# A change to a kernel

A Trainium2 kernel in raw Bass. Each change is traced through the code before it is run; then its result is given, and at the end why.

## The inputs

From the reference program:

~~~python
kernel_name = 'mk_adaln_ffn_d1_seqx_r8_603a12'
~~~

The reference program's inputs, by name, type and shape:

~~~text
x: float32 [128, 32, 512]
cond_128: float32 [128, 128]
L0_cond_W0: float32 [128, 128]
L0_cond_b0: float32 [128]
L0_cond_W1: float32 [128, 128]
L0_cond_b1: float32 [128]
L0_cond_W2: float32 [128, 8]
L0_cond_b2: float32 [8]
L0_cond_weight: float32 [8, 32, 32, 1]
L0_cond_bias_k: float32 [8, 32]
L0_ffn_w_gate: float32 [1376, 512]
L0_ffn_w_up: float32 [1376, 512]
L0_ffn_w_down: float32 [512, 1376]
~~~

## The kernel

This version passes the check below.

~~~python
import concourse.bass as bass
from concourse import mybir
from contextlib import ExitStack
P = 128
GROUP = 32
B, C, D = 128, 32, 512
BT = P // C
TILES = B // BT
K = 8
OQ = P // (BT * K)
F = 1376
FG = F // GROUP
SLICES = [16, 16, 11]
OFF = [0, 512, 1024]
DG = D // GROUP
DC = D // P
FC = (F + P - 1) // P
FP = FC * P
ROWS = (F + P - 1) // P
LAST = F - (ROWS - 1) * P
EXP16 = 0x7F80
MIN16 = 27 << 7
BIAS16 = 7 << 7
QMAX = 240.0
def adaln_mx_ffn(nc, x, cond, W0, b0, W1, b1, W2, b2, cw, cb, wg, wu, wd, out):
    f32, bf16, f8 = mybir.dt.float32, mybir.dt.bfloat16, mybir.dt.float8e4
    i32, i16 = mybir.dt.int32, mybir.dt.int16
    ALU, ACT, AX = mybir.AluOpType, mybir.ActivationFunctionType, mybir.AxisListType
    x_rows = x.rearrange("(t b) c d -> (b c) t d", b=BT)
    out_rows = out.rearrange("(t b) c d -> (b c) t d", b=BT)
    with ExitStack() as ctx:
        def sb(name, shape, dt):
            return ctx.enter_context(nc.sbuf_tensor(name, shape, dt))
        def pb(name, shape, dt):
            return ctx.enter_context(nc.psum_tensor(name, shape, dt))
        def sem(name):
            return ctx.enter_context(nc.semaphore(name))
        X = sb("X", [P, TILES * D], f32)
        wgT = sb("wgT", [P, DC, F], bf16)
        wuT = sb("wuT", [P, DC, F], bf16)
        wdT = sb("wdT", [P, FC, D], bf16)
        RING = 6
        wnat = sb("wnat", [P, RING, 2, D], f32)
        dnat = sb("dnat", [P, DC, F], f32)
        wq8 = sb("wq8", [P, F], f8)
        wq16 = sb("wq16", [P, F], bf16)
        wd16 = sb("wd16", [P, FP], bf16)
        wmax = sb("wmax", [P, FG], f32)
        wexp = sb("wexp", [P, FG], i16)
        wsc = sb("wsc", [P, 3, FG], bf16)
        winv = sb("winv", [P, FG], f32)
        identf = sb("identf", [P, P], f32)
        ident = sb("ident", [P, P], bf16)
        bdmask = sb("bdmask", [P, BT, C], f32)
        pick_t = sb("pick_t", [P, TILES], f32)
        pick_b = sb("pick_b", [P, BT], f32)
        condn = sb("condn", [P, P], f32)
        condT = sb("condT", [P, P], f32)
        w0s = sb("w0s", [P, P], f32)
        w1s = sb("w1s", [P, P], f32)
        w2s = sb("w2s", [P, K], f32)
        b0c = sb("b0c", [P, 1], f32)
        b1c = sb("b1c", [P, 1], f32)
        b2r = sb("b2r", [P, K], f32)
        h0T = sb("h0T", [P, P], f32)
        h1T = sb("h1T", [P, P], f32)
        logit = sb("logit", [P, K], f32)
        lmax = sb("lmax", [P, 1], f32)
        eatt = sb("eatt", [P, K], f32)
        esum = sb("esum", [P, 1], f32)
        erec = sb("erec", [P, 1], f32)
        att = sb("att", [P, K], f32)
        attm = sb("attm", [P, OQ, BT, K], f32)
        attR = sb("attR", [P, OQ, TILES], f32)
        cwbd = sb("cwbd", [P, C // OQ, P], f32)
        cbbd = sb("cbbd", [BT * K, P], f32)
        aggT = sb("aggT", [P, TILES, C], f32)
        abias = sb("abias", [P, TILES], f32)
        bd = sb("bd", [P, BT, C], f32)
        c32 = sb("c32", [P, D], f32)
        xmax = sb("xmax", [P, DG], f32)
        xexp = sb("xexp", [P, DG], i16)
        xsc = sb("xsc", [P, DG], bf16)
        xinv = sb("xinv", [P, DG], f32)
        xq8 = sb("xq8", [P, D], f8)
        xq16 = sb("xq16", [P, D], bf16)
        xd16 = sb("xd16", [P, D], bf16)
        xT = sb("xT", [P, 2, DC, P], bf16)
        h32 = sb("h32", [P, 2, F], f32)
        hmax = sb("hmax", [P, FG], f32)
        hexp = sb("hexp", [P, FG], i16)
        hsc = sb("hsc", [P, 2, FG], bf16)
        hinv = sb("hinv", [P, FG], f32)
        hq8 = sb("hq8", [P, F], f8)
        hq16 = sb("hq16", [P, F], bf16)
        hd16 = sb("hd16", [P, FP], bf16)
        hT = sb("hT", [P, 2, FC, P], bf16)
        yo = sb("yo", [P, 2, D], f32)
        G = [pb(f"G{n}", [P, 512], f32) for n in range(2)]
        U = [pb(f"U{n}", [P, 512], f32) for n in range(2)]
        Y = pb("Y", [P, 512], f32)
        CP = pb("CP", [P, 512], f32)
        TA = pb("TA", [P, 1024], bf16)
        GB = G[0][:, :].bitcast(bf16)
        AGG, AGG_AT = 2, 5
        x_first, x_second, x_rest = sem("x_first"), sem("x_second"), sem("x_rest")
        cond_in, cwb_in = sem("cond_in"), sem("cwb_in")
        mlp_in = [sem(f"mlp_in{n}") for n in range(3)]
        w_in = [sem(f"w_in{n}") for n in range(RING)]
        d_in = [sem(f"d_in{n}") for n in range(4)]
        pool_c = sem("pool_c")
        logit_r = sem("logit_r")
        dve_c = sem("dve_c")
        act_c = sem("act_c")
        pe_c = sem("pe_c")
        wmax_r, wexp_r, wsc_r, winv_r = sem("wmax_r"), sem("wexp_r"), sem("wsc_r"), sem("winv_r")
        wa_r, wconv_r, wclamp_r, wq_r, wt_r, wt_out = (sem(n) for n in (
            "wa_r", "wconv_r", "wclamp_r", "wq_r", "wt_r", "wt_out"))
        wdt_r = sem("wdt_r")
        gu_r = sem("gu_r")
        silu_r = sem("silu_r")
        mul_r = sem("mul_r")
        hmax_r = sem("hmax_r")
        hexp_r, hsc_r, hinv_r = sem("hexp_r"), sem("hsc_r"), sem("hinv_r")
        ha_r = sem("ha_r")
        hconv_r, hclamp_r = sem("hconv_r"), sem("hclamp_r")
        hq_r = sem("hq_r")
        ht_r = sem("ht_r")
        y_r, y_out, yo_r = sem("y_r"), sem("y_out"), sem("yo_r")
        bd_r, c_r, c_out = sem("bd_r"), sem("c_r"), sem("c_out")
        xmax_r, xexp_r, xsc_r, xinv_r = sem("xmax_r"), sem("xexp_r"), sem("xsc_r"), sem("xinv_r")
        xa_r, xconv_r, xclamp_r, xq_r = sem("xa_r"), sem("xconv_r"), sem("xclamp_r"), sem("xq_r")
        xt_r = sem("xt_r")
        hclamp_go, xclamp_go, hconv_go, xconv_go, sp_go = (sem(n) for n in (
            "hclamp_go", "xclamp_go", "hconv_go", "xconv_go", "sp_go"))
        stored = [sem(f"stored{n}") for n in range(2)]
        block = ctx.enter_context(nc.Block())
        def gj(ap, g):
            return ap.rearrange("p (g j) -> p g j", g=g)
        def jg(ap, g):
            return ap.rearrange("p (j g) -> p g j", g=g)
        def per_group(ap, g):
            return ap.unsqueeze(2).broadcast_to([P, g, GROUP])
        def wide(ap):
            return ap[:, 0:1024].rearrange("p (s j g) -> p s j g", s=2, g=16)
        def wide_scale(ap):
            return ap[:, 0:32].rearrange("p (s g) -> p s g", s=2).unsqueeze(2).broadcast_to([P, 2, GROUP, 16])
        def tail(ap):
            return ap[:, 1024:F].rearrange("p (j g) -> p j g", g=SLICES[2])
        def tail_scale(ap):
            return ap[:, 32:FG].unsqueeze(1).broadcast_to([P, GROUP, SLICES[2]])
        def wide_groups(ap):
            return ap[:, 0:1024].rearrange("p (s j g) -> p s g j", s=2, g=16)
        def wide_natural(ap):
            return ap[:, 0:1024].rearrange("p (s g j) -> p s g j", s=2, g=16)
        def upper(ap):
            return ap.bitcast(i16).rearrange("p (n two) -> p n two", two=2)[:, :, 1]
        def pairs(n):
            return n + max(0, n - ROWS)
        class At:
            def __init__(self, base, reg=None):
                self.base, self.reg, self.par = base, reg, base % 2
            def lin(self, k, c):
                v = k * self.base + c
                return v if self.reg is None else self.reg * (2 * k) + v
            def has(self, d):
                return self.reg is not None or 0 <= self.base + d < TILES
        def wait(eng, s, at, k, c):
            if at.reg is not None or k * at.base + c > 0:
                eng.wait_ge(s, at.lin(k, c))
        def pass_waits(eng, s):
            eng.sem_inc(s, 1)
        START = (0, 1, 2, "logits", 3, "softmax", 4, "spread", 5, 6, 7, "aggregate", At(-3), 8)
        MIDDLE = START + (9, At(-2), 10, At(-1), 11, 12)
        SP_ORDER = MIDDLE + (13, 14, At(0), 15, At(1), 16, At(2))
        PE_ORDER = MIDDLE + (At(0), At(1), At(2))
        ACT_ORDER = MIDDLE + ("convert 12", "convert 13", At(0), "convert 14", At(1), At(2))
        POOL_ORDER = MIDDLE + (13, 14, At(0), At(1), At(2))
        DVE_ORDER = START + (9, At(-2), 10, "round -2", At(-1), 11, "round -1", 12, 13, 14, At(0), 15, At(1), 16,
                             At(2))
        def prologue(weights, events, step, order):
            events["mlp"]()
            for item in order:
                if isinstance(item, str) and item in events:
                    events[item]()
                elif isinstance(item, int):
                    weights(item)
                elif isinstance(item, At):
                    step(item)
        nothing = {name: lambda: None for name in ("mlp", "logits", "softmax", "spread", "aggregate")}
        def run(eng, step):
            step(At(3))
            with eng.Fori(0, (TILES - 8) // 2) as r:
                for u in range(2):
                    step(At(4 + u, r))
            for i in range(TILES - 4, TILES + 3):
                step(At(i))
        def scales(dve, mx, ex, sc, inv, mx_r, mx_n, ex_r, sc_r, inv_r, used_r, used_n, at, k):
            def exponent():
                wait(dve, mx_r, at, *mx_n)
                dve.tensor_scalar(ex, upper(mx), EXP16, None, ALU.bitwise_and).then_inc(ex_r, 1)
            def scale():
                wait(dve, ex_r, at, 1, k)
                dve.tensor_scalar(sc.bitcast(i16), ex, float(MIN16), float(-BIAS16), ALU.max, ALU.add).then_inc(sc_r, 1)
            def inverse():
                wait(dve, sc_r, at, 1, k)
                wait(dve, used_r, at, *used_n)
                dve.tensor_scalar(inv.bitcast(i32), sc.bitcast(i16), -65536.0, float(254 << 23),
                                  ALU.mult, ALU.add).then_inc(inv_r, 1)
            return exponent, scale, inverse
        @block.sync
        def _(sp):
            def load_rows(r):
                n = P if r < ROWS - 1 else LAST
                if r >= RING:
                    sp.wait_ge(wclamp_r, r - RING + 1)
                for m, w in enumerate((wg, wu)):
                    sp.dma_start(wnat[0:n, r % RING, m, :], w[r * P:r * P + n, :]).then_inc(w_in[r % RING], 16)
            def load_experts(bl):
                for q in range(OQ):
                    r = (q * BT + bl) * K
                    sp.dma_start(cwbd[r:r + K, :, C * bl:C * bl + C],
                                 cw[:, q * C // OQ:(q + 1) * C // OQ, :]).then_inc(cwb_in, 16)
                sp.dma_start(cbbd[K * bl:K * bl + K, C * bl:C * bl + C], cb).then_inc(cwb_in, 16)
            load_rows(0)
            sp.dma_start(w1s[:, :], W1).then_inc(mlp_in[1], 16)
            sp.dma_start(b1c[:, :], b1.rearrange("(p a) -> p a", a=1)).then_inc(mlp_in[1], 16)
            load_rows(1)
            sp.dma_start(w2s[:, :], W2).then_inc(mlp_in[2], 16)
            sp.dma_start(b2r[:, :], b2.rearrange("(a k) -> a k", a=1).broadcast_to([P, K])).then_inc(mlp_in[2], 16)
            for r in range(2, RING):
                load_rows(r)
            sp.wait_ge(pool_c, 8)
            for bl in range(BT):
                load_experts(bl)
                if bl == BT - 2:
                    load_rows(RING)
            sp.dma_start(X[:, 0:4 * D].rearrange("p (t d) -> p t d", d=D), x_rows[:, 0:4, :]).then_inc(x_first, 16)
            for r in range(RING + 1, ROWS):
                load_rows(r)
            for n in range(DC):
                sp.dma_start(dnat[:, n, :], wd[n * P:(n + 1) * P, :]).then_inc(d_in[n], 16)
            for n in range(4, TILES, 4):
                sp.dma_start(X[:, n * D:(n + 4) * D].rearrange("p (t d) -> p t d", d=D),
                             x_rows[:, n:n + 4, :]).then_inc(x_second if n == 4 else x_rest, 16)
            def weights(n):
                if n - 2 >= ROWS:
                    sp.wait_ge(wq_r, pairs(n - 1))
                    c = (n - 2 - ROWS) * P
                    sp.dma_start_transpose(wdT[:, :, c:c + P], wd16[:, :]).then_inc(wdt_r, 16)
            def step(at):
                if at.has(1):
                    slot = (at.par + 1) % 2
                    wait(sp, xq_r, at, 1, 2)
                    pass_waits(sp, sp_go)
                    wait(sp, gu_r, at, 3, 0)
                    pass_waits(sp, sp_go)
                    sp.dma_start_transpose(xT[:, slot, :, :], xd16[:, :]).then_inc(xt_r, 16)
                if at.has(-1):
                    slot = (at.par + 1) % 2
                    if at.base == 1:
                        sp.wait_ge(pool_c, 14)
                    wait(sp, hq_r, at, 2, 0)
                    pass_waits(sp, sp_go)
                    wait(sp, y_r, at, 1, -2)
                    pass_waits(sp, sp_go)
                    sp.dma_start_transpose(hT[:, slot, :, :], hd16[:, :]).then_inc(ht_r, 16)
                if at.has(-3):
                    wait(sp, yo_r, at, 1, -2)
                    slot = (at.par + 1) % 2
                    sp.dma_start(out_rows[:, bass.ds(at.lin(1, -3), 1), :],
                                 yo[:, slot:slot + 1, :]).then_inc(stored[slot], 16)
            prologue(weights, nothing, step, SP_ORDER)
            run(sp, step)
            for n in range(2):
                sp.wait_ge(stored[n], 16 * (TILES // 2 + 1))
        @block.gpsimd
        def _(pool):
            pool.memset(wd16[:, F:FP], 0.0).then_inc(pool_c, 1)
            pool.memset(identf[:, :], 0.0).then_inc(pool_c, 1)
            pool.memset(ident[:, :], 0.0).then_inc(pool_c, 1)
            pool.wait_ge(pool_c, 3)
            pool.affine_select(out=identf[:, :], in_=identf[:, :], compare_op=ALU.not_equal, fill=1.0,
                               base=0, pattern=[[-1, P]], channel_multiplier=1).then_inc(pool_c, 1)
            pool.affine_select(out=ident[:, :], in_=ident[:, :], compare_op=ALU.not_equal, fill=1.0,
                               base=0, pattern=[[-1, P]], channel_multiplier=1).then_inc(pool_c, 1)
            pool.memset(cwbd[:, :, :], 0.0).then_inc(pool_c, 1)
            pool.memset(attR[:, :, :], 0.0).then_inc(pool_c, 1)
            pool.memset(cbbd[:, :], 0.0).then_inc(pool_c, 1)
            pool.memset(bdmask[:, :, :], 0.0).then_inc(pool_c, 1)
            pool.wait_ge(pool_c, 9)
            for bl in range(BT):
                pool.memset(bdmask[C * bl:C * bl + C, bl, :], 1.0).then_inc(pool_c, 1)
                pool.wait_ge(pool_c, 10 + bl)
            pool.memset(hd16[:, F:FP], 0.0).then_inc(pool_c, 1)
            def weights(n):
                if n >= ROWS + 4:
                    return
                pool.wait_ge(winv_r, n + 1)
                if n < ROWS:
                    v, g = wnat[:, n % RING, :, :].rearrange("p m (g j) -> p (m g) j", j=GROUP), 2 * DG
                else:
                    v, g = gj(dnat[:, n - ROWS, :], FG), FG
                pool.tensor_tensor(v, v, per_group(winv[:, 0:g], g), ALU.mult).then_inc(wa_r, 1)
            def step(at):
                if at.has(3):
                    if at.base == -3:
                        pool.wait_ge(dve_c, 11 + OQ)
                        pool.wait_ge(pool_c, 13)
                    wait(pool, c_r, at, 1, 3)
                    pool.tensor_tensor(bd[:, :, :], aggT[:, bass.ds(at.lin(1, 3), 1), :].broadcast_to([P, BT, C]),
                                       bdmask[:, :, :], ALU.mult).then_inc(bd_r, 1)
                if at.has(-1):
                    wait(pool, hinv_r, at, 1, 0)
                    h = h32[:, (at.par + 1) % 2, :]
                    pool.tensor_tensor(wide(h), wide(h), wide_scale(hinv[:, :]), ALU.mult).then_inc(ha_r, 1)
                    pool.tensor_tensor(tail(h), tail(h), tail_scale(hinv[:, :]), ALU.mult).then_inc(ha_r, 1)
                if at.has(2):
                    wait(pool, xinv_r, at, 1, 3)
                    v = gj(c32[:, :], DG)
                    pool.tensor_tensor(v, v, per_group(xinv[:, :], DG), ALU.mult).then_inc(xa_r, 1)
                if at.has(-3):
                    wait(pool, y_out, at, 1, -2)
                    slot = (at.par + 1) % 2
                    pool.tensor_tensor(yo[:, slot, :], yo[:, slot, :], X[:, bass.ds(at.lin(D, -3 * D), D)],
                                       ALU.add).then_inc(yo_r, 1)
            prologue(weights, nothing, step, POOL_ORDER)
            run(pool, step)
        @block.scalar
        def _(act):
            act.dma_start(condn[:, :], cond).then_inc(cond_in, 16)
            act.dma_start(w0s[:, :], W0).then_inc(mlp_in[0], 16)
            act.dma_start(b0c[:, :], b0.rearrange("(p a) -> p a", a=1)).then_inc(mlp_in[0], 16)
            def mlp():
                act.wait_ge(pe_c, 2)
                act.activation(h0T[:, :], Y[:, 0:P], ACT.Gelu, bias=b0c[:, 0:1]).then_inc(act_c, 1)
                act.wait_ge(pe_c, 3)
                act.activation(h1T[:, :], Y[:, 0:P], ACT.Gelu, bias=b1c[:, 0:1]).then_inc(act_c, 1)
            def logits():
                act.wait_ge(dve_c, 5)
                act.activation(eatt[:, :], logit[:, :], ACT.Exp, accum_out=esum[:, 0:1]).then_inc(act_c, 1)
            def convert(n):
                width = 2 * D if n < ROWS else F
                act.wait_ge(wclamp_r, pairs(n + 1))
                if n:
                    act.wait_ge(wq_r, pairs(n))
                act.activation(wq16[:, 0:width], wq8[:, 0:width], ACT.Copy).then_inc(wconv_r, 1)
            def weights(n):
                if n >= 1:
                    convert(n - 1)
                if n >= 2:
                    rows_out(n - 2)
            def rows_out(r):
                s = min(r // 4, 2)
                g, g0 = SLICES[s], 4 * r - OFF[s] // GROUP
                ng = min(4, g - g0)
                for m, (bank, wT) in enumerate(((TA, wgT), (GB, wuT))):
                    act.wait_ge(wt_r, 2 * r + m + 1)
                    dst = wT[:, :, OFF[s]:OFF[s] + g * GROUP].rearrange("p k (j g) -> p k g j", g=g)
                    act.activation(dst[:, :, g0:g0 + ng, :],
                                   bank[:, 0:DC * P].rearrange("p (k g j) -> p k g j", k=DC, g=4)[:, :, 0:ng, :],
                                   ACT.Copy).then_inc(wt_out, 1)
            def silu(at, s):
                wait(act, gu_r, at, 3, s + 1)
                wait(act, hclamp_r, at, 1, -1)
                o, w = OFF[s], SLICES[s] * GROUP
                act.activation(h32[:, at.par, o:o + w], G[(at.par + s) % 2][:, 0:w], ACT.Silu).then_inc(silu_r, 1)
            def step(at):
                if at.has(0):
                    silu(at, 0)
                if at.has(-3):
                    wait(act, y_r, at, 1, -2)
                    slot = (at.par + 1) % 2
                    n = 16 * ((at.base - 3) // 2 + 1)
                    act.wait_ge(stored[slot], n if at.reg is None else at.reg * 16 + n)
                    act.activation(yo[:, slot, :], Y[:, :], ACT.Copy).then_inc(y_out, 1)
                if at.has(0):
                    silu(at, 1)
                    silu(at, 2)
                if at.has(-1):
                    wait(act, hclamp_r, at, 1, 0)
                    wait(act, hq_r, at, 2, -2)
                    pass_waits(act, hconv_go)
                    act.activation(hq16[:, :], hq8[:, :], ACT.Copy).then_inc(hconv_r, 1)
                if at.has(3):
                    if at.base == -3:
                        act.wait_ge(dve_c, 11 + OQ)
                    wait(act, c_r, at, 1, 4)
                    wait(act, xclamp_r, at, 1, 3)
                    act.activation(c32[:, :], CP[:, :], ACT.Identity,
                                   bias=abias[:, bass.ds(at.lin(1, 3), 1)]).then_inc(c_out, 1)
                if at.has(2):
                    wait(act, xclamp_r, at, 1, 3)
                    wait(act, xq_r, at, 1, 2)
                    pass_waits(act, xconv_go)
                    act.activation(xq16[:, :], xq8[:, :], ACT.Copy).then_inc(xconv_r, 1)
            prologue(weights, {**nothing, "mlp": mlp, "logits": logits,
                               "convert 11": lambda: convert(11), "convert 12": lambda: convert(12),
                               "convert 13": lambda: convert(13), "convert 14": lambda: convert(14)}, step, ACT_ORDER)
            run(act, step)
        @block.vector
        def _(dve):
            for n in range(2):
                dve.sem_inc(stored[n], 16)
            dve.wait_ge(pool_c, 5)
            ib = identf[:, :].rearrange("p (t b) -> p t b", b=BT)
            dve.tensor_reduce(pick_t[:, :], ib, AX.X, ALU.add).then_inc(dve_c, 1)
            dve.tensor_reduce(pick_b[:, :], ib.rearrange("p t b -> p b t"), AX.X, ALU.add).then_inc(dve_c, 1)
            def mlp():
                dve.wait_ge(pe_c, 1)
                dve.tensor_copy(condT[:, :], Y[:, 0:P]).then_inc(dve_c, 1)
            def logits():
                dve.wait_ge(pe_c, 4)
                dve.wait_ge(mlp_in[2], 32)
                dve.tensor_tensor(logit[:, :], Y[:, 0:K], b2r[:, :], ALU.add).then_inc(logit_r, 1)
                dve.wait_ge(logit_r, 1)
                dve.tensor_reduce(lmax[:, :], logit[:, :], AX.X, ALU.max).then_inc(dve_c, 1)
                dve.wait_ge(dve_c, 4)
                dve.tensor_scalar(logit[:, :], logit[:, :], lmax[:, 0:1], None, ALU.subtract).then_inc(dve_c, 1)
            def softmax():
                dve.wait_ge(act_c, 3)
                dve.reciprocal(erec[:, :], esum[:, :]).then_inc(dve_c, 1)
                dve.wait_ge(dve_c, 6)
                dve.tensor_scalar(att[:, :], eatt[:, :], erec[:, 0:1], None, ALU.mult).then_inc(dve_c, 1)
                dve.wait_ge(dve_c, 7)
                dve.tensor_tensor(attm[:, :, :, :].rearrange("p q b k -> p b q k"),
                                  att[:, :].unsqueeze(1).unsqueeze(1).broadcast_to([P, BT, OQ, K]),
                                  pick_b[:, :].unsqueeze(2).unsqueeze(3).broadcast_to([P, BT, OQ, K]),
                                  ALU.mult).then_inc(dve_c, 1)
            def spread():
                dve.wait_ge(pe_c, 5)
                dve.wait_ge(pool_c, 8)
                for q in range(OQ):
                    r = q * BT * K
                    dve.tensor_copy(attR[r:r + BT * K, q, :], Y[r:r + BT * K, 0:TILES]).then_inc(dve_c, 1)
            def aggregate():
                dve.wait_ge(pe_c, 6)
                outs = aggT[:, :, :].rearrange("p t (q o) -> p o q t", q=OQ)
                for n in range(2):
                    dve.tensor_copy(outs[:, 4 * n:4 * n + 4, :, :],
                                    U[n][:, :].rearrange("p (o q t) -> p o q t", q=OQ, t=TILES)).then_inc(dve_c, 1)
                dve.tensor_copy(abias[:, :], Y[:, 0:TILES]).then_inc(dve_c, 1)
            def tile_scales(n):
                down = n - ROWS
                g = 2 * DG if down < 0 else FG
                if down < 0:
                    dve.wait_ge(w_in[n % RING], 32 * (n // RING + 1))
                    src = wnat[:, n % RING, :, :].rearrange("p m (g j) -> p (m g) j", j=GROUP)
                else:
                    dve.wait_ge(d_in[down], 16)
                    src = gj(dnat[:, down, :], FG)
                dve.tensor_reduce(wmax[:, 0:g], src, AX.X, ALU.max, apply_absolute_value=True).then_inc(wmax_r, 1)
                return scales(dve, wmax[:, 0:g], wexp[:, 0:g], wsc[:, n % 3, 0:g], winv[:, 0:g], wmax_r, (1, 1),
                              wexp_r, wsc_r, winv_r, wa_r, (1, 0), At(n), 1)
            def round8(n):
                dve.wait_ge(wa_r, n + 1)
                if n:
                    dve.wait_ge(wconv_r, n)
                src = wnat[:, n % RING, :, :].rearrange("p m d -> p (m d)") if n < ROWS else dnat[:, n - ROWS, :]
                dve.tensor_scalar(wide_groups(wq8[:, :]), wide_natural(src), QMAX, -QMAX, ALU.min, ALU.max,
                                  saturate=False).then_inc(wclamp_r, 1)
                if n >= ROWS:
                    dve.tensor_scalar(jg(wq8[:, 1024:F], SLICES[2]), gj(src[:, 1024:F], SLICES[2]), QMAX, -QMAX, ALU.min, ALU.max,
                                      saturate=False).then_inc(wclamp_r, 1)
            def rescale(n):
                dve.wait_ge(wconv_r, n + 1)
                if n > ROWS:
                    dve.wait_ge(wdt_r, 16 * (n - ROWS))
                elif n:
                    dve.wait_ge(wt_r, 2 * n)
                sc = wsc[:, n % 3, :]
                dve.tensor_tensor(wide(wd16[:, :]), wide(wq16[:, :]), wide_scale(sc), ALU.mult).then_inc(wq_r, 1)
                if n >= ROWS:
                    dve.tensor_tensor(tail(wd16[:, :]), tail(wq16[:, :]), tail_scale(sc), ALU.mult).then_inc(wq_r, 1)
            def weights(n):
                steps = tile_scales(n) if n < ROWS + 4 else ()
                for k, part in enumerate(steps):
                    part()
                    if k == 0 and n >= 2:
                        rescale(n - 2)
                if n >= ROWS + 4:
                    rescale(n - 2)
                if 1 <= n < ROWS + 5:
                    round8(n - 1)
            def mul(at, s):
                wait(dve, silu_r, at, 3, s + 1)
                o, w = OFF[s], SLICES[s] * GROUP
                dve.tensor_tensor(h32[:, at.par, o:o + w], h32[:, at.par, o:o + w], U[(at.par + s) % 2][:, 0:w],
                                  ALU.mult).then_inc(mul_r, 1)
            def round_x(at):
                wait(dve, xa_r, at, 1, 3)
                wait(dve, xconv_r, at, 1, 2)
                pass_waits(dve, xclamp_go)
                dve.tensor_scalar(jg(xq8[:, :], DG), gj(c32[:, :], DG), QMAX, -QMAX, ALU.min, ALU.max,
                                  saturate=False).then_inc(xclamp_r, 1)
            def step(at):
                h = h32[:, at.par, :]
                if at.has(1):
                    wait(dve, xconv_r, at, 1, 2)
                    wait(dve, xt_r, at, 16, 16)
                    dve.tensor_tensor(xd16[:, :].rearrange("p (j g) -> p j g", g=DG),
                                      xq16[:, :].rearrange("p (j g) -> p j g", g=DG),
                                      xsc[:, :].unsqueeze(1).broadcast_to([P, GROUP, DG]), ALU.mult).then_inc(xq_r, 1)
                if at.has(2):
                    wait(dve, c_out, at, 1, 3)
                    dve.tensor_reduce(xmax[:, :], gj(c32[:, :], DG), AX.X, ALU.max,
                                      apply_absolute_value=True).then_inc(xmax_r, 1)
                if at.has(0):
                    mul(at, 0)
                if at.has(2):
                    for part in scales(dve, xmax[:, :], xexp[:, :], xsc[:, :], xinv[:, :], xmax_r, (1, 3),
                                       xexp_r, xsc_r, xinv_r, xa_r, (1, 2), at, 3):
                        part()
                if at.has(0):
                    mul(at, 1)
                if at.has(-1):
                    wait(dve, ha_r, at, 2, 0)
                    wait(dve, hconv_r, at, 1, -1)
                    pass_waits(dve, hclamp_go)
                    dve.tensor_scalar(hq8[:, :], h32[:, (at.par + 1) % 2, :], QMAX, -QMAX, ALU.min, ALU.max,
                                      saturate=False).then_inc(hclamp_r, 1)
                if at.has(0):
                    wait(dve, mul_r, at, 3, 2)
                    dve.tensor_reduce(hmax[:, 0:32].rearrange("p (s g) -> p s g", s=2), wide_groups(h),
                                      AX.X, ALU.max, apply_absolute_value=True).then_inc(hmax_r, 1)
                    mul(at, 2)
                if at.has(2) and at.base >= 0:
                    round_x(at)
                if at.has(0):
                    wait(dve, mul_r, at, 3, 3)
                    dve.tensor_reduce(hmax[:, 32:FG], jg(h[:, 1024:F], SLICES[2]), AX.X, ALU.max,
                                      apply_absolute_value=True).then_inc(hmax_r, 1)
                if at.has(0):
                    for part in scales(dve, hmax[:, :], hexp[:, :], hsc[:, at.par, :], hinv[:, :], hmax_r, (2, 2),
                                       hexp_r, hsc_r, hinv_r, ha_r, (2, 0), at, 1):
                        part()
                if at.has(-1):
                    wait(dve, hconv_r, at, 1, 0)
                    wait(dve, ht_r, at, 16, -16)
                    sc = hsc[:, (at.par + 1) % 2, :]
                    dve.tensor_tensor(wide(hd16[:, :]), wide(hq16[:, :]), wide_scale(sc), ALU.mult).then_inc(hq_r, 1)
                    dve.tensor_tensor(tail(hd16[:, :]), tail(hq16[:, :]), tail_scale(sc), ALU.mult).then_inc(hq_r, 1)
            prologue(weights, {"mlp": mlp, "logits": logits, "softmax": softmax, "spread": spread,
                               "aggregate": aggregate, "round -2": lambda: round_x(At(-2)),
                           "round -1": lambda: round_x(At(-1))}, step, DVE_ORDER)
            run(dve, step)
        @block.tensor
        def _(pe):
            def mlp():
                pe.wait_ge(cond_in, 16)
                pe.wait_ge(pool_c, 5)
                pe.matmul(Y[:, 0:P], condn[:, :], identf[:, :], start=True, stop=True).then_inc(pe_c, 1)
                pe.wait_ge(dve_c, 3)
                pe.wait_ge(mlp_in[0], 32)
                pe.matmul(Y[:, 0:P], w0s[:, :], condT[:, :], start=True, stop=True).then_inc(pe_c, 1)
                pe.wait_ge(act_c, 1)
                pe.wait_ge(mlp_in[1], 32)
                pe.matmul(Y[:, 0:P], w1s[:, :], h0T[:, :], start=True, stop=True).then_inc(pe_c, 1)
                pe.wait_ge(act_c, 2)
                pe.wait_ge(mlp_in[2], 32)
                pe.matmul(Y[:, 0:K], h1T[:, :], w2s[:, :], start=True, stop=True).then_inc(pe_c, 1)
            def softmax():
                pe.wait_ge(dve_c, 8)
                pe.matmul(Y[:, 0:TILES], attm[:, :, :, :].rearrange("p q b k -> p (q b k)"), pick_t[:, :],
                          start=True, stop=True).then_inc(pe_c, 1)
            def spread():
                pe.wait_ge(dve_c, 8 + OQ)
                pe.wait_ge(cwb_in, 16 * (OQ + 1) * BT)
                pe.matmul(Y[:, 0:TILES], cbbd[:, :], attR[0:BT * K, 0, :], start=True, stop=True)
            def weights(n):
                if AGG_AT <= n < AGG_AT + AGG:
                    for o in range(8 * (n - AGG_AT) // AGG, 8 * (n + 1 - AGG_AT) // AGG):
                        last = pe.matmul(U[o // 4][:, (o % 4) * P:(o % 4 + 1) * P], cwbd[:, o, :],
                                         attR[:, :, :].rearrange("p q t -> p (q t)"), start=True, stop=True)
                    if n == AGG_AT + AGG - 1:
                        last.then_inc(pe_c, 1)
                if n >= 2:
                    transposes(n - 2)
            def transposes(n):
                pe.wait_ge(wq_r, pairs(n + 1))
                for m, bank in enumerate((TA, GB)):
                    if n:
                        pe.wait_ge(wt_out, 2 * n - 1 + m)
                    for k in range(DC):
                        last = pe.transpose(bank[:, k * P:(k + 1) * P], wd16[:, m * D + k * P:m * D + (k + 1) * P],
                                            ident[:, :])
                    last.then_inc(wt_r, 1)
            def gate_up(at, s):
                wait(pe, mul_r, at, 3, s - 1)
                if s == 0:
                    wait(pe, xt_r, at, 16, 16)
                w = SLICES[s] * GROUP
                slot = (at.par + s) % 2
                for k in range(DC):
                    for bank, wT in ((G[slot], wgT), (U[slot], wuT)):
                        last = pe.matmul(bank[:, 0:w], xT[:, at.par, k, :], wT[:, k, OFF[s]:OFF[s] + w],
                                         start=(k == 0), stop=(k == DC - 1))
                last.then_inc(gu_r, 1)
            def down(at):
                wait(pe, ht_r, at, 16, -16)
                wait(pe, y_out, at, 1, -2)
                for c in range(FC):
                    n = P if c < FC - 1 else LAST
                    last = pe.matmul(Y[:, :], hT[0:n, at.par, c, :], wdT[0:n, c, :], start=(c == 0),
                                     stop=(c == FC - 1))
                last.then_inc(y_r, 1)
            def step(at):
                if at.base == 0:
                    pe.wait_ge(wt_out, 2 * ROWS)
                if at.has(0):
                    gate_up(at, 0)
                    gate_up(at, 1)
                if at.has(3):
                    if at.base == -3:
                        pe.wait_ge(x_first, 16)
                    if at.base == 1:
                        pe.wait_ge(x_second, 16)
                    if at.base == 3:
                        pe.wait_ge(x_rest, 16 * (TILES // 4 - 2))
                    wait(pe, bd_r, at, 1, 4)
                    wait(pe, c_out, at, 1, 3)
                    pe.matmul(CP[:, :], bd[:, :, :].rearrange("p b o -> p (b o)"), X[:, bass.ds(at.lin(D, 3 * D), D)],
                              start=True, stop=True).then_inc(c_r, 1)
                if at.has(0):
                    gate_up(at, 2)
                if at.base == 2:
                    pe.wait_ge(wdt_r, 16 * DC)
                    pe.wait_ge(dve_c, 11 + OQ)
                if at.has(-2):
                    down(at)
            prologue(weights, {**nothing, "mlp": mlp, "softmax": softmax, "spread": spread}, step, PE_ORDER)
            run(pe, step)
_INS = ['x', 'cond_128', 'L0_cond_W0', 'L0_cond_b0', 'L0_cond_W1', 'L0_cond_b1', 'L0_cond_W2', 'L0_cond_b2',
        'L0_cond_weight', 'L0_cond_bias_k', 'L0_ffn_w_gate', 'L0_ffn_w_up', 'L0_ffn_w_down']
_OUTS = [((128, 32, 512), 'float32')]
def kernel(**inputs):
    import numpy as _np
    import concourse.bacc as _bacc
    from concourse import mybir as _mybir
    from concourse.bass_utils import run_bass_kernel_spmd as _run
    nc = _bacc.Bacc("TRN2", target_bir_lowering=False, num_devices=1)
    arrays, args = {}, []
    for name in _INS:
        a = _np.ascontiguousarray(inputs[name])
        if name == 'L0_cond_weight':
            a = a.reshape(a.shape[:3])
        arrays[f"in_{name}_dram"] = a
        args.append(nc.dram_tensor(f"in_{name}_dram", a.shape, _mybir.dt.from_np(a.dtype), kind="ExternalInput").ap())
    for i, (shape, dtype) in enumerate(_OUTS):
        dt = _mybir.dt.from_np(_np.dtype(dtype))
        args.append(nc.dram_tensor(f"out_{i}_dram", shape, dt, kind="ExternalOutput").ap())
    adaln_mx_ffn(nc, *args)
    r = _run(nc, [arrays], core_ids=[0])
    return r.results[0]["out_0_dram"]
~~~

## The check

Each version is built for the chip and then run in the instruction-level simulator with its race detector on. The run must end, and the outputs must be finite and agree with the reference within bounds. A version can fail by a data race, a semaphore race, a deadlock, NaN or inf, wrong values, a read of memory that it has not written, or a refusal by the build. The simulator fills memory that was never written with NaN and refuses most reads of bytes that still belong to an earlier tile.

## Change 1, to the kernel above

~~~diff
--- before.py
+++ after.py
@@ -44,7 +44,7 @@
         dnat = sb("dnat", [P, DC, F], f32)
         wq8 = sb("wq8", [P, F], f8)
         wq16 = sb("wq16", [P, F], bf16)
-        wd16 = sb("wd16", [P, FP], bf16)
+        wd16 = sb("wd16", [P, 2, FP], bf16)
         wmax = sb("wmax", [P, FG], f32)
         wexp = sb("wexp", [P, FG], i16)
         wsc = sb("wsc", [P, 3, FG], bf16)
@@ -172,11 +172,11 @@
             eng.sem_inc(s, 1)
         START = (0, 1, 2, "logits", 3, "softmax", 4, "spread", 5, 6, 7, "aggregate", At(-3), 8)
         MIDDLE = START + (9, At(-2), 10, At(-1), 11, 12)
-        SP_ORDER = MIDDLE + (13, 14, At(0), 15, At(1), 16, At(2))
+        SP_ORDER = MIDDLE + (13, At(0), 14, At(1), 15, 16, At(2))
         PE_ORDER = MIDDLE + (At(0), At(1), At(2))
-        ACT_ORDER = MIDDLE + ("convert 12", "convert 13", At(0), "convert 14", At(1), At(2))
-        POOL_ORDER = MIDDLE + (13, 14, At(0), At(1), At(2))
-        DVE_ORDER = START + (9, At(-2), 10, "round -2", At(-1), 11, "round -1", 12, 13, 14, At(0), 15, At(1), 16,
+        ACT_ORDER = MIDDLE + ("convert 12", At(0), "convert 13", At(1), "convert 14", At(2))
+        POOL_ORDER = MIDDLE + (13, At(0), At(1), 14, At(2))
+        DVE_ORDER = START + (9, At(-2), 10, "round -2", At(-1), 11, "round -1", 12, 13, At(0), 14, At(1), 15, 16,
                              At(2))
         def prologue(weights, events, step, order):
             events["mlp"]()
@@ -247,7 +247,7 @@
                 if n - 2 >= ROWS:
                     sp.wait_ge(wq_r, pairs(n - 1))
                     c = (n - 2 - ROWS) * P
-                    sp.dma_start_transpose(wdT[:, :, c:c + P], wd16[:, :]).then_inc(wdt_r, 16)
+                    sp.dma_start_transpose(wdT[:, :, c:c + P], wd16[:, n % 2, :]).then_inc(wdt_r, 16)
             def step(at):
                 if at.has(1):
                     slot = (at.par + 1) % 2
@@ -276,7 +276,7 @@
                 sp.wait_ge(stored[n], 16 * (TILES // 2 + 1))
         @block.gpsimd
         def _(pool):
-            pool.memset(wd16[:, F:FP], 0.0).then_inc(pool_c, 1)
+            pool.memset(wd16[:, :, F:FP], 0.0).then_inc(pool_c, 1)
             pool.memset(identf[:, :], 0.0).then_inc(pool_c, 1)
             pool.memset(ident[:, :], 0.0).then_inc(pool_c, 1)
             pool.wait_ge(pool_c, 3)
@@ -464,14 +464,12 @@
                                       saturate=False).then_inc(wclamp_r, 1)
             def rescale(n):
                 dve.wait_ge(wconv_r, n + 1)
-                if n > ROWS:
-                    dve.wait_ge(wdt_r, 16 * (n - ROWS))
-                elif n:
-                    dve.wait_ge(wt_r, 2 * n)
+                if n > 1:
+                    dve.wait_ge(*((wt_r, 2 * (n - 1)) if n < ROWS + 2 else (wdt_r, 16 * (n - 1 - ROWS))))
                 sc = wsc[:, n % 3, :]
-                dve.tensor_tensor(wide(wd16[:, :]), wide(wq16[:, :]), wide_scale(sc), ALU.mult).then_inc(wq_r, 1)
+                dve.tensor_tensor(wide(wd16[:, n % 2, :]), wide(wq16[:, :]), wide_scale(sc), ALU.mult).then_inc(wq_r, 1)
                 if n >= ROWS:
-                    dve.tensor_tensor(tail(wd16[:, :]), tail(wq16[:, :]), tail_scale(sc), ALU.mult).then_inc(wq_r, 1)
+                    dve.tensor_tensor(tail(wd16[:, n % 2, :]), tail(wq16[:, :]), tail_scale(sc), ALU.mult).then_inc(wq_r, 1)
             def weights(n):
                 steps = tile_scales(n) if n < ROWS + 4 else ()
                 for k, part in enumerate(steps):
@@ -582,7 +580,7 @@
                     if n:
                         pe.wait_ge(wt_out, 2 * n - 1 + m)
                     for k in range(DC):
-                        last = pe.transpose(bank[:, k * P:(k + 1) * P], wd16[:, m * D + k * P:m * D + (k + 1) * P],
+                        last = pe.transpose(bank[:, k * P:(k + 1) * P], wd16[:, n % 2, m * D + k * P:m * D + (k + 1) * P],
                                             ident[:, :])
                     last.then_inc(wt_r, 1)
             def gate_up(at, s):
~~~

### Trace

1. The diff, in order.
 - `wd16` becomes `[P, 2, FP]` bf16.
 - `SP_ORDER`, `ACT_ORDER`, `POOL_ORDER` and `DVE_ORDER` interleave weight tiles 13 to 15 with `At(0)` and `At(1)`.
 - The SP transposing DMA reads `wd16[:, n % 2, :]` and still increments `wdt_r`.
 - The gpsimd memset pads columns 1376 to 1407 of both slots.
 - `rescale(n)` waits two tiles back on `wt_r` or `wdt_r`, and writes slot `n % 2`.
 - PE transposes read slot `n % 2`.

2. Space. `wd16` grows by 1408 x 2 = 2816 bytes per partition. X 65536, wgT and wuT 22016, wdT 11264, wnat 24576, dnat 22016, wq8 and wq16 4128, and the new wd16 5632 make 155168. The small tensors through attR bring 161556; cwbd through xinv bring 173140; the remaining x, h and yo tensors end at 206030. The Trainium skill's SBUF page gives about 208 KiB usable, 212992 bytes. It fits with about 6.8 KiB left.

3. Operands. Slot 1 starts at byte 2816 of the tensor, 88 x 32, so the transpose's 32-byte alignment is kept relative to the tensor's start. `wide` and `tail` receive a two-dimensional `[P, 1408]` slice as before. PE reads bf16 columns 0 to 1023 of a slot. All are legal.

4. Does any read meet unwritten bytes in slot 1? `rescale(1)` writes columns 0:1024 of slot 1 before `transposes(1)`, which waits `pairs(2)` = 2 on `wq_r`. Tile 11 writes slot 1 through `wide` and `tail`, tile 12 writes slot 0. Columns 1376:1408 come from `pool.memset(wd16[:, :, F:FP], 0.0)`, and SP has passed `sp.wait_ge(pool_c, 8)`. Every byte has a writer first.

5. Slot reuse for row tiles. `rescale(2)` waits `wt_r` >= 2, which is both banks of `transposes(0)`. `rescale(6)` waits 10, `transposes(4)`. `rescale(11)` waits 20, `transposes(9)` on slot 1; `rescale(12)` waits 22, `transposes(10)` on slot 0. Only PE increments `wt_r`, and the TensorE page states that matmuls finish in program order, so these values name the right tile.

6. Slot reuse for down tiles. `rescale(13)` takes slot 1, last read by tile 11's DMA, and waits `wdt_r` >= 16 x (13-1-11) = 16. `rescale(14)` takes slot 0, read by tile 12's DMA, and waits 32. The numbers count the right DMAs if they finish in order. The question of which increments supply them is left to step 9.

7. Does the new interleaving deadlock? `convert 12` on ACT waits `wclamp_r` 15 and `wq_r` 13, both produced by DVE 13, ahead of DVE `At(0)`. DVE 14 needs `wconv_r` 13 from `convert 12`, `wa_r` 14 from gpsimd 13, and `d_in[3]`. `convert 13` after ACT `At(0)` waits `wclamp_r` 17 and `wq_r` 15, from DVE 14, which follows DVE `At(0)`. ACT `At(0)` itself wants only DVE `At(0)` (`xclamp_r` 3) and PE.
 Gpsimd 14 comes after gpsimd `At(1)`, which wants `hinv_r` 1 and `xinv_r` 4, from DVE `At(0)` and `At(1)`; DVE's wait for `wa_r` 15 is in 15, later. `convert 14` waits `wclamp_r` 19 and `wq_r` 17 from DVE 15. DVE 16 waits `wconv_r` 15 and `wdt_r` 32. SP 14 waits `wq_r` 15, SP 15 waits 17, SP 16 waits 19. PE blocks on `wdt_r` 64 in `At(2)` before `down`, and SP 16 precedes SP `At(2)`. No cycle is left.

8. The shared `wq8`, `wq16` and `wsc`. `round8(13)` waits `wconv_r` 13, so `convert(12)` has read `wq8`. `convert(13)` waits `wq_r` 15, so `rescale(12)` has read `wq16`. `scale` for tile 14 rewrites `wsc` slot 2, last used by `rescale(11)`, already issued in DVE 13 and signalled through `wq_r` to `convert(12)`, whose `wconv_r` 13 DVE awaits in `rescale(12)` before that `scale`. These close.

9. Can `wdt_r` hold increments of two DMAs at once? Previously `rescale(12)` waited `wdt_r` >= 16, and `rescale(13)` waited 32, so each DMA had landed before the next could be issued. Now `rescale(12)` waits only `wt_r` 22.
 SP at 13 issues tile 11's DMA once `wq_r` >= 13. SP `At(0)` then waits `xq_r` 2, skips the zero `gu_r` wait, and issues an xT transpose. SP at 14 waits `wq_r` 15 and issues tile 12's DMA. Nothing on SP waits `wdt_r`.
 Indirect paths: DVE `At(0)` awaits `xt_r` 16, which counts tile 0's xT DMA, issued in SP `At(-1)` before tile 11's DMA. `rescale(12)` adds `wconv_r` and `wt_r`, neither of which depends on tile 11's DMA. So tile 12's DMA may be issued while tile 11's is unfinished.

10. Is `rescale(13)`'s wait then safe? Between, DVE `At(1)` awaits `xt_r` 32, an xT DMA issued after tile 11's DMA on the same SP queue. The Trainium skill's DMA page says completion is not FIFO per issuing engine, and that two in-flight DMAs sharing one semaphore can meet a wait by mixing their increments. So `wdt_r` >= 16 can be met partly by tile 12's increments while tile 11's DMA still reads slot 1. `rescale(14)`'s wait for 32 has the same ambiguity between tiles 12 and 13, since tile 13's DMA is issued after the wait for 16 only.
 The kernel elsewhere keeps separate semaphores for such loads (`d_in[n]`, `w_in[...]`, `stored[slot]`) or waits for the whole total (`x_rest`, `cwb_in`), and PE's `wdt_r` 64 is such a total. The two intermediate waits are the exceptions.

11. Weighing. Space, padding, `wt_r` reuse and the engine orders all close. The remaining fault is the intermediate wait on `wdt_r` with two DMAs outstanding: the unordered increments are a property of the code on every schedule, whereas the resulting overwrite of slot 1 needs unlucky timing. The expected first failure is a semaphore race at `rescale(13)`'s wait. The residual doubt is whether the detector treats DMAs of the one SP queue as ordered.

Verdict before the run: it fails with a semaphore race (chance of passing: 27 in 100).

### Result

The version failed with a semaphore race.

~~~text
SemaphoreRace: DVE (I-1212) waits for semaphore $133 wdt_r >= 32, which can be met by SP (I-127) (incremented it to 32) and also by SP (I-139) (incremented it to 48): on hardware the wait may pass after either.
~~~

## Trying a fix

Step 10 found it: the message is the ambiguity noted for `rescale(14)`, whose wait for 32 counts tile 12's DMA but admits tile 13's, reaching 48. Each `wd16` slot needs its own semaphore, which also mends `rescale(13)`; PE must then await both totals.

~~~diff
--- before.py
+++ after.py
@@ -117,5 +117,5 @@
         wa_r, wconv_r, wclamp_r, wq_r, wt_r, wt_out = (sem(n) for n in (
             "wa_r", "wconv_r", "wclamp_r", "wq_r", "wt_r", "wt_out"))
-        wdt_r = sem("wdt_r")
+        wdt_r = [sem(f"wdt_r{n}") for n in range(2)]
         gu_r = sem("gu_r")
         silu_r = sem("silu_r")
@@ -248,5 +248,5 @@
                     sp.wait_ge(wq_r, pairs(n - 1))
                     c = (n - 2 - ROWS) * P
-                    sp.dma_start_transpose(wdT[:, :, c:c + P], wd16[:, n % 2, :]).then_inc(wdt_r, 16)
+                    sp.dma_start_transpose(wdT[:, :, c:c + P], wd16[:, n % 2, :]).then_inc(wdt_r[n % 2], 16)
             def step(at):
                 if at.has(1):
@@ -466,5 +466,5 @@
                 dve.wait_ge(wconv_r, n + 1)
                 if n > 1:
-                    dve.wait_ge(*((wt_r, 2 * (n - 1)) if n < ROWS + 2 else (wdt_r, 16 * (n - 1 - ROWS))))
+                    dve.wait_ge(*((wt_r, 2 * (n - 1)) if n < ROWS + 2 else (wdt_r[n % 2], 16 * ((n - ROWS) // 2))))
                 sc = wsc[:, n % 3, :]
                 dve.tensor_tensor(wide(wd16[:, n % 2, :]), wide(wq16[:, :]), wide_scale(sc), ALU.mult).then_inc(wq_r, 1)
@@ -623,5 +623,6 @@
                     gate_up(at, 2)
                 if at.base == 2:
-                    pe.wait_ge(wdt_r, 16 * DC)
+                    for n in range(2):
+                        pe.wait_ge(wdt_r[n], 8 * DC)
                     pe.wait_ge(dve_c, 11 + OQ)
                 if at.has(-2):
~~~

Tiles 11 and 13 count on one semaphore, 12 and 14 on the other. `rescale(13)` and `rescale(14)` each wait for 16, and the next DMA on that semaphore follows their own writes through `wq_r`, so its increments come after the wait. PE awaits 32 on each, the full total. One more semaphore and one more PE wait are small risks; a fault in the new interleaving that the message hid is the larger one. Chance of passing: 88 in 100.

The patched version passed the check.

The run confirms the patched version under the check; it was not run on a chip. The patch cures the fault: both intermediate waits now count one DMA on a semaphore whose next DMA is issued only after the wait. It adds no order between tile 12's DMA and tile 13's, keeps both slots and the interleaving, and costs one semaphore and one PE wait. No run shows that `rescale(13)` needed mending. A semaphore for each slot is one cure and not the only one: for `rescale(14)`, an SP wait for tile 12's DMA before tile 13's is issued would also do.

## Why change 1 failed

By the rule in the message and on the Trainium skill's DMA page, a wait for a count must not be reachable through an increment that it does not count. Such an increment is safe when it is ordered after the wait or after the counted ones; tile 13's increments are ordered after neither. Before the change `rescale(13)` itself waited for tile 12's DMA, so tile 13's was not issued until it had landed. A chip is exposed: mixed increments can fill a count early, and `rescale(14)` could then overwrite slot 0 while it is read (not run).

The trace in hindsight. The forecast was right. Steps 9 and 10 decided it: tile 12's DMA may be issued before tile 11's has landed, and the wait for 32 is named.

Step 11 is false in "at `rescale(13)`'s wait": that wait is for 16, while the reported one belongs to `rescale(14)`. The earlier wait was not reported; likely the `xt_r` 32 wait in DVE `At(1)` covered it in the checker. On each ring that both use, the increment of that xT DMA comes after tile 11's reads. If the xT DMA uses every engine that tile 11's DMA uses, step 10 is also false where it lets the wait for 16 pass while tile 11's DMA still reads slot 1.

Step 10 is false in "The two intermediate waits are the exceptions": `xt_r` and `ht_r` are also single DMA semaphores with intermediate waits. Those waits are safe, because each next DMA is issued only after DVE has waited for the one before.

On step 11's doubt, sharing the SP queue did not clear the reported pair. The space and `wt_r` counts hold.

To carry over. When a buffer written for DMAs goes from one slot to two and its reuse wait moves a tile back, check whether two DMAs now in flight increment the same semaphore; an intermediate wait that an earlier wait has not already covered then needs the increments that it does not count to come after it or after the counted ones, and one semaphore per slot gives that here.
